# A change to a kernel

A Trainium2 kernel in raw Bass. Each change is traced through the code before it is run; then its result is given, and at the end why.

## The inputs

From the reference program:

~~~python
kernel_name = 'mk_metaformer_d1_conv_nchw256_r4_f57372'
_drawn_inputs = setup_inputs
def setup_inputs(seed: int=0):
    np.random.seed(seed)
    _w = jnp.asarray
    def _rec_inputs():
        import jax
        import jax.numpy as jnp
        _gk = jax.random.key(seed)
        x = -7.109e-05 + 0.9999 * jax.random.normal(jax.random.fold_in(_gk, 1), (16, 64, 32, 32), jnp.float32)
        return x
    x = _rec_inputs()
    def _L0_conv_setup():
        import jax, jax.numpy as jnp
        import numpy as np
        B, C, H, W_ = (16, 64, 32, 32)
        key = jax.random.key(seed)
        k1, k2 = jax.random.split(key)
        x = jax.random.normal(k1, (B, C, H, W_), dtype=jnp.float32)
        Wm = jax.random.normal(k2, (C, C), dtype=jnp.float32) * (1.0 / np.sqrt(C))
        b = jnp.zeros((C,), dtype=jnp.float32)
        return {'x': x, 'W': Wm, 'b': b}
    _L0_conv_all = _L0_conv_setup()
    _L0_conv_in = {k: v for k, v in _L0_conv_all.items() if k in ('W', 'b')}
    del _L0_conv_all
    def _L0_ffn_setup():
        import math
        import jax, jax.numpy as jnp
        import numpy as np
        CAPACITY_FACTOR = 1.25
        key = jax.random.key(seed)
        ks = jax.random.split(key, 5)
        B, L, D, F, E = (8, 2048, 64, 256, 8)
        h = jax.random.normal(ks[0], (B, L, D), dtype=jnp.float32)
        gate_w = jax.random.normal(ks[1], (D, E), dtype=jnp.float32) * 0.02
        gate_b = jnp.zeros((E,), dtype=jnp.float32)
        w1 = jax.random.normal(ks[2], (E, D, F), dtype=jnp.float32) * (1.0 / math.sqrt(D))
        b1 = jnp.zeros((E, F), dtype=jnp.float32)
        w2 = jax.random.normal(ks[3], (E, F, D), dtype=jnp.float32) * (1.0 / math.sqrt(F))
        b2 = jnp.zeros((E, D), dtype=jnp.float32)
        return {'h': h, 'gate_w': gate_w, 'gate_b': gate_b, 'w1': w1, 'b1': b1, 'w2': w2, 'b2': b2}
    _L0_ffn_all = _L0_ffn_setup()
    _L0_ffn_in = {k: v for k, v in _L0_ffn_all.items() if k in ('gate_w', 'gate_b', 'w1', 'b1', 'w2', 'b2')}
    del _L0_ffn_all
    return {'x': x, 'L0_conv_W': _L0_conv_in['W'], 'L0_conv_b': _L0_conv_in['b'], 'L0_ffn_gate_w': _L0_ffn_in['gate_w'], 'L0_ffn_gate_b': _L0_ffn_in['gate_b'], 'L0_ffn_w1': _L0_ffn_in['w1'], 'L0_ffn_b1': _L0_ffn_in['b1'], 'L0_ffn_w2': _L0_ffn_in['w2'], 'L0_ffn_b2': _L0_ffn_in['b2']}
def setup_inputs(seed=0):
    import zlib
    import numpy as np
    out = dict(_drawn_inputs(seed))
    spreads = {'L0_conv_b': (0.0, 0.529),
     'L0_ffn_gate_b': (0.0, 0.1),
     'L0_ffn_b1': (0.0, 0.8),
     'L0_ffn_b2': (0.0, 0.8)}
    factors = {}
    for name, (base, spread) in spreads.items():
        noise = np.random.default_rng([zlib.crc32(name.encode()), seed]).standard_normal(out[name].shape)
        drawn = base * np.exp(spread * noise) if base else spread * noise
        out[name] = jnp.asarray(drawn.astype(out[name].dtype))
    for name, factor in factors.items():
        out[name] = (out[name] * factor).astype(out[name].dtype)
    return out
~~~

## The kernel

This version passes the check below. Parts that the changes do not touch are left out, as marked.

~~~python
import concourse.bass as bass
from concourse import mybir
from contextlib import ExitStack
NB, C, HW = 16, 64, 1024
P = 128
NG = NB // 2
TT = HW // P
S = 2 * TT
E, F = 8, 256
NTOK = NB * HW
CAP = -(-NTOK * 5 // (4 * E))
SLOTS = E * CAP
ROW = C + 2
ST = CAP // P
UT = 4
NU = ST // UT
YG = 4
SIDE = 32
SURE = 1
class Group:
    def __init__(self, loop, offset):
        self.g = 2 * loop + offset
        self.u = offset % 2
        self.half = loop + offset // 2
class Turn:
    def __init__(self, loop, offset, front=True, back=True, ahead=True):
        self.i = 2 * loop + offset
        self.front = Group(loop, offset) if front else None
        self.back = Group(loop, offset - 1) if back else None
        self.ahead = Group(loop, offset + 1) if ahead else None
def unit_at(k, local):
    k, local = k + local // (2 * NU), local % (2 * NU)
    return k, local, 2 * NU * k + local, 2 * k + local // NU, local // NU, local % NU, local % 2
def build(nc, x, conv_w, conv_b, gate_w, gate_b, w1, b1, w2, b2, const, dft, out):
    fp32, bf16, u32, i32 = mybir.dt.float32, mybir.dt.bfloat16, mybir.dt.uint32, mybir.dt.int32
    ALU, ACT, AX = mybir.AluOpType, mybir.ActivationFunctionType, mybir.AxisListType
    slot_rows = nc.dram_tensor("slot_rows", (SLOTS, ROW), fp32, kind="Internal").ap()
    token_out = nc.dram_tensor("token_out", (NTOK, C), fp32, kind="Internal").ap()
    x_rows = x.rearrange("b c h w -> (b c) (h w)")
    out_rows = out.rearrange("b c h w -> (b c) (h w)")
    with ExitStack() as ctx:
        def sb(name, shape, dt=fp32):
            return ctx.enter_context(nc.sbuf_tensor(name, shape, dt))
        def ps(name, shape):
            return ctx.enter_context(nc.psum_tensor(name, shape, fp32))
        def sem(name):
            return ctx.enter_context(nc.semaphore(name))
# ... lines 48 to 53 left out
        ident, centre, before, ones, dft_rows, own_q, scan_keep, e_less_8, token_of = views
# ... lines 55 to 74 left out
        sq1 = sb("sq1", [P, S, C])
        xn = sb("xn", [P, S, C])
        mix = sb("mix", [P, S, C])
        x1 = sb("x1", [P, S, C])
# ... lines 79 to 82 left out
        squares = [sb(f"squares{i}", [P, S]) for i in range(2)]
        variance = [sb(f"variance{i}", [P, S]) for i in range(2)]
        logvar = [sb(f"logvar{i}", [P, S]) for i in range(2)]
        root = [sb(f"root{i}", [P, S]) for i in range(2)]
        newton = [sb(f"newton{i}", [P, S]) for i in range(2)]
        rstd = [sb(f"rstd{i}", [P, S]) for i in range(2)]
        mean_n = sb("mean_n", [P, S])
        col = sb("col", [C, 2])
        colb = sb("colb", [C, 2, P])
        mean_q = sb("mean_q", [P, 4, S])
        row_freq = sb("row_freq", [4 * S, 2 * P])
        cf_exp = sb("cf_exp", [C, 2])
        cf_den = sb("cf_den", [C, 2])
# ... lines 96 to 104 left out
        den = sb("den", [P, S])
        pick = sb("pick", [P, S])
        hot = sb("hot", [P, 2, E, TT])
        run = sb("run", [P, 2, E, TT])
        counts_held = sb("counts_held", [P, E], i32)
        carry = sb("carry", [P, E])
        start = sb("start", [P, 2, E])
        place = sb("place", [P, 2, E, TT])
        own = sb("own", [P, 2, E, TT])
        rank = sb("rank", [P, S])
        slot_f = sb("slot_f", [P, S])
        over = sb("over", [P, S])
        token_f = sb("token_f", [P, S])
# ... lines 118 to 134 left out
        def flat(tile):
            return tile[:].rearrange("p s c -> p (s c)")[:, 0:HW]
        y_in = [x_in[0][:], x_in[1][:], flat(rows[0]), flat(rows[1])]
        o_sb = [flat(mix), flat(sq2), flat(x1), flat(xn)]
        psX = ps("psX", [P, HW])
        psC = ps("psC", [P, HW])
        psD = ps("psD", [P, HW])
        psT = ps("psT", [P, 512])
        psM = ps("psM", [P, 512])
        p_freq = psT[0:4 * S, 0:2 * P]
        p_col = psT[0:C, 256:258]
        p_z = psT[0:C, 258:260]
        p_cf = psT[:, 0:P]
        p_sf = psM[:, 0:C]
        p_log = psM[:, P:2 * P]
        p_base = psD[:, 512:512 + 2 * E]
        p_sum = psD[:, 512 + 2 * E:512 + 3 * E]
        centre_in = sem("centre_in")
        token_counted = sem("token_counted")
        const_in = sem("const_in")
        gw_zero = sem("gw_zero")
        warm_set = sem("warm_set")
        eps_set = sem("eps_set")
# ... lines 158 to 168 left out
        x_loaded = [sem(f"x_loaded{i}") for i in range(2)]
        x_centred = sem("x_centred")
        x_turned = sem("x_turned")
        squared1 = sem("squared1")
        squared2 = sem("squared2")
        xn_done = sem("xn_done")
        mean_done = sem("mean_done")
        col_mm = sem("col_mm")
        col_done = sem("col_done")
        freq_mm = sem("freq_mm")
        freq_done = sem("freq_done")
        cf_mm = sem("cf_mm")
        cf_exp_done = sem("cf_exp_done")
# ... lines 182 to 184 left out
        colb_done = sem("colb_done")
        cf_read = sem("cf_read")
        squares_summed = [sem(f"squares_summed{i}") for i in range(2)]
        log_done = [sem(f"log_done{i}") for i in range(2)]
        root_done = [sem(f"root_done{i}") for i in range(2)]
        mean_split = sem("mean_split")
        x1_done = sem("x1_done")
        x1_kept = sem("x1_kept")
        x1_turned = sem("x1_turned")
        x1T_done = sem("x1T_done")
        x1_centred = sem("x1_centred")
        logits_mm = sem("logits_mm")
        logits_read = sem("logits_read")
        below_done = sem("below_done")
        exp_done = sem("exp_done")
        numbered = sem("numbered")
        run_done = sem("run_done")
        base_mm = sem("base_mm")
        base_read = sem("base_read")
        rows_done = sem("rows_done")
        slots_done = sem("slots_done")
        rows_out = [sem(f"rows_out{i}") for i in range(2)]
        dve_step = sem("dve_step")
        first_slots = sem("first_slots")
        slot_loaded = [sem(f"slot_loaded{i}") for i in range(2)]
# ... lines 210 to 227 left out
        out_turned = sem("out_turned")
        out_added = sem("out_added")
        stored = [sem(f"stored{i}") for i in range(YG)]
        N_CONST = 2 * 16
        N_WEIGHTS = 6 * 16
        N_SETUP = 4
        FIRST_STEPS = 7
        TURN_STEPS = 25
        LAST_STEPS = 18
        SET_STEPS = 4
        A_STEPS = SET_STEPS + FIRST_STEPS + (NG - 1) * TURN_STEPS - 1 + LAST_STEPS
        def wait_past(engine, semaphore, value):
            if not isinstance(value, int) or value > 0:
                engine.wait_ge(semaphore, value)
        def each_turn(engine, body):
            body(Turn(0, 0, back=False))
            body(Turn(0, 1))
            body(Turn(0, 2))
            with engine.Fori(1, NG // 2 - 1) as k:
                for o in range(2):
                    body(Turn(k, 1 + o))
            body(Turn(0, NG - 1, ahead=False))
            body(Turn(0, NG, front=False, ahead=False))
        def each_pair(engine, body):
            body(0, False)
            with engine.Fori(1, E // 2 - 1) as k:
                body(k, False)
            body(E // 2 - 1, True)
        FIRST, OTHERS = slice(0, UT), slice(UT, ST)
        def each_out(engine, body):
            for b in range(YG):
                body(b, 0, b)
            with engine.Fori(1, NG // YG) as k:
                for b in range(YG):
                    body(YG * k + b, k, b)
# ... lines 263 to 280 left out
            def load_x(k, u):
                sp.wait_ge(x_turned, 2 * k + u + 1)
                sp.dma_start(x_in[u][:], x_rows[bass.ds((2 * k + u + 2) * P, P), :]).then_inc(x_loaded[u], 16)
# ... lines 284 to 293 left out
            def load_slots(k, u):
                sp.dma_start(slot_in[u][:], slot_rows[bass.ds((2 * k + u) * CAP, CAP), :]
                             .rearrange("(j p) c -> p j c", p=P)).then_inc(slot_loaded[u], 16)
            def load_weights(k, u):
                e = 2 * k + u
                for a in range(2):
                    sp.dma_start(w1_in[u][a * C:(a + 1) * C, :], w1[bass.ds(e, 1), :, :]
                                 .rearrange("a d f -> (a d) f")).then_inc(w_loaded[u], 16)
                sp.dma_start(w2_in[u][:], w2[bass.ds(e, 1), :, :]
                             .rearrange("a (h f) c -> f (a h) c", h=2)).then_inc(w_loaded[u], 16)
# ... lines 304 to 318 left out
            def load_y(g, u):
                sp.dma_start(y_in[u], token_out[bass.ds(g * S * P, S * P), :]
                             .rearrange("(p j) c -> p (j c)", p=P)).then_inc(y_loaded[u], 16)
# ... lines 322 to 333 left out
        def _(pool):
            nc.gpsimd.iota(token_i[:], pattern=[[1, S]], base=0, channel_multiplier=S).then_inc(token_counted, 1)
            pool.wait_ge(slot_init, E * 16)
            def start(work):
                pool.sem_inc(work, 1)
# ... lines 339 to 342 left out
            def dispatch(T):
                G = T.back
# ... lines 345 to 350 left out
                for s in range(S):
                    pool.indirect_dma_start(
                        out=slot_rows, out_offset=bass.IndirectOffsetOnAxis(ap=slots[G.u][:, s:s + 1], axis=0),
                        in_=rows[G.u][:, s, :], in_offset=None,
                        bounds_check=last_slot, oob_is_err=False).then_inc(rows_out[G.u], 16)
            each_turn(pool, dispatch)
            nc.gpsimd.memset(pool_mark[:], 0.0).then_inc(all_sent, 1)
# ... lines 358 to 362 left out
            def landed(b):
                pool.wait_ge(y_out[b], sent[b])
                pool.sem_inc(y_free, 1)
            def pair(k, last):
                for local in range(2 * NU):
# ... lines 368 to 371 left out
                    def scatter(i):
                        pool.indirect_dma_start(
                            out=token_out, out_offset=bass.IndirectOffsetOnAxis(ap=ids[:, UT * b + i, 1:2], axis=0),
                            in_=ys[b][:, i, :], in_offset=None,
                            bounds_check=last_token, oob_is_err=False).then_inc(y_out[b], 16)
                        if b >= SURE:
                            pool.reg_add(sent[b], sent[b], 16)
# ... lines 379 to 393 left out
        def _(act):
            act.dma_start(kc[:, 0:2 * P], const[:, 0:2 * P]).then_inc(centre_in, 16)
            act.preload_act_table_set("natural_log_exp_and_others")
            def square_ahead(G):
                act.wait_ge(x_centred, G.g + 1)
                wait_past(act, squares_summed[0], G.g)
                nc.scalar.activation(sq1[:].rearrange("p s c -> p (s c)"), psC[:], ACT.Square).then_inc(squared1, 1)
            def rough_root(G, norm):
                act.wait_ge(squares_summed[norm], G.g + 1)
                nc.scalar.activation(logvar[norm][:], squares[norm][:], ACT.Ln, bias=eps[norm][:, 0:1],
                                     scale=1.0 / C).then_inc(log_done[norm], 1)
                act.wait_ge(log_done[norm], G.g + 1)
                nc.scalar.activation(root[norm][:], logvar[norm][:], ACT.Exp, scale=-0.5).then_inc(root_done[norm], 1)
            def a_turn(T):
# ... lines 408 to 413 left out
                if T.front:
                    act.wait_ge(freq_mm, i + 1)
                    nc.scalar.copy(row_freq[:], p_freq).then_inc(freq_done, 1)
                    nc.scalar.activation(cf_exp[:], p_z, ACT.Exp, bias=ncb[:, 0:1], scale=-1.0).then_inc(cf_exp_done, 1)
                    act.wait_ge(cf_col_done, i + 1)
                    nc.scalar.copy(colb[:], cf_col[:].unsqueeze(2).to_broadcast([C, 2, P])).then_inc(colb_done, 1)
                if T.back:
                    act.wait_ge(below_done, i)
                    nc.scalar.activation(expo[:], below[:], ACT.Exp).then_inc(exp_done, 1)
                if T.ahead:
                    square_ahead(T.ahead)
                for half in range(2):
                    if T.front:
                        if half == 0:
                            wait_past(act, x1_kept, i)
                        act.wait_ge(x1_turned, 2 * i + half + 1)
                        nc.scalar.copy(x1T[:, 512 * half:512 * (half + 1)], psT[:]).then_inc(x1T_done, 1)
                    if T.ahead and half == 0:
                        rough_root(T.ahead, 0)
                if T.front:
                    act.wait_ge(x1T_done, 2 * i + 2)
                    nc.scalar.copy(x1T_all[:, bass.ds(i, 1), :].rearrange("p a n -> p (a n)"),
                                   x1T[:]).then_inc(x1_kept, 1)
                    for half in range(2):
                        act.wait_ge(x1_centred, 2 * i + half + 1)
                        wait_past(act, squares_summed[1], i)
                        nc.scalar.activation(sq2[:, 8 * half:8 * half + 8, :].rearrange("p s c -> p (s c)"),
                                             psD[:, 512 * half:512 * (half + 1)], ACT.Square).then_inc(squared2, 1)
            act.wait_ge(eps_set, 2)
            square_ahead(Group(0, 0))
            rough_root(Group(0, 0), 0)
            act.wait_ge(setup_mm, N_SETUP)
            nc.scalar.copy(cgw[:], psM[:, 0:2 * E]).then_inc(setup_done, 1)
            nc.scalar.copy(cwT[:], psM[0:C, 64:64 + C]).then_inc(setup_done, 1)
            nc.scalar.mul(ncb[:], psM[0:C, 128:129], -1.0).then_inc(setup_done, 1)
            nc.scalar.copy(b1_cols[:], psM[:, 256:256 + 2 * E]).then_inc(setup_done, 1)
            each_turn(act, a_turn)
            def flatten(k, u, cols=slice(0, ST)):
                if cols.stop == UT:
                    act.wait_ge(first_slots, 16)
                else:
                    act.wait_ge(slot_loaded[u], 16 * (k + 1))
                wait_past(act, slots_turned, (2 * k + u - 1) * NU)
                nc.scalar.copy(x_flat[u][:, C * cols.start:C * cols.stop].rearrange("p (j c) -> p j c", c=C),
                               slot_in[u][:, cols, 0:C]).then_inc(x_first_flat if cols.stop == UT else x_flat_done, 1)
            def take_turned(k, local):
                k, local, n, e, u, j, w = unit_at(k, local)
                act.wait_ge(slots_turned, n + 1)
                wait_past(act, hid_mm, n - 1)
                nc.scalar.copy(xT[w][:], (psT, psM)[w][:, 0:2 * P]).then_inc(xT_done, 1)
            def relu(k, local):
                k, local, n, e, u, j, w = unit_at(k, local)
                if j == 0:
                    act.wait_ge(b1_done, e + 1)
                act.wait_ge(hid_mm, n + 1)
                wait_past(act, y_mm, n - 1)
                for half in range(2):
                    last = nc.scalar.activation(
                        hid[w][:, half, :, :],
                        (psX, psC)[w][:].rearrange("p (a h n) -> p h a n", a=2, h=2)[:, half, :, :],
                        ACT.Relu, bias=b1_in[u][:, half:half + 1])
                last.then_inc(hid_done, 1)
            def take_y(k, local):
                k, local, n, e, u, j, w = unit_at(k, local)
                act.wait_ge(y_mm, n + 1)
                wait_past(act, y_turned, n - 1)
                nc.scalar.copy(yT[w][:], psD[:, 512 * w:512 * w + 2 * P]).then_inc(yT_done, 1)
            flatten(0, 0, FIRST)
            take_turned(0, 0)
# ... lines 483 to 501 left out
            def store(g, k, b):
                act.wait_ge(out_added, g + 1)
                act.dma_start(out_rows[bass.ds(g * P, P), :], o_sb[b]).then_inc(stored[b], 16)
            each_out(act, store)
        @block.vector
        def _(dve):
# ... lines 508 to 512 left out
            nc.vector.memset(empty_row[:], 1.0).then_inc(empty_set, 1)
            nc.vector.memset(carry[:], 0.0).then_inc(dve_step, 1)
            dve.wait_ge(weights_in, N_WEIGHTS)
            nc.vector.tensor_copy(gb[:], gb8[:].unsqueeze(1).unsqueeze(3)
                                  .to_broadcast([P, 2, E, TT])).then_inc(dve_step, 1)
            dve.wait_ge(centre_in, 16)
            dve.wait_ge(const_in, N_CONST)
# ... lines 520 to 523 left out
            class Steps:
                def __init__(self, base):
                    self.base, self.n = base, 0
                def done(self, instruction):
                    instruction.then_inc(dve_step, 1)
                    self.n += 1
                    return self.n
                def wait(self, n):
                    dve.wait_ge(dve_step, self.base + n)
            def sum_squares(st, i, norm, eps_value):
                nc.vector.tensor_reduce(squares[norm][:], (sq1, sq2)[norm][:], AX.X, ALU.add).then_inc(
                    squares_summed[norm], 1)
                dve.wait_ge(squares_summed[norm], i + 1)
                return st.done(nc.vector.tensor_scalar(variance[norm][:], squares[norm][:], 1.0 / C, eps_value,
                                                       ALU.mult, ALU.add))
            def newton_step(st, i, norm):
                y, q = root[norm][:], newton[norm][:]
                dve.wait_ge(root_done[norm], i + 1)
                st.wait(st.done(nc.vector.tensor_tensor(q, y, y, ALU.mult)))
                st.wait(st.done(nc.vector.scalar_tensor_tensor(q, q, -0.5, variance[norm][:], ALU.mult, ALU.mult)))
                st.wait(st.done(nc.vector.scalar_tensor_tensor(rstd[norm][:], q, 1.5, y, ALU.add, ALU.mult)))
            def over_c(tile):
                return tile.unsqueeze(2).to_broadcast([P, S, C])
            def thc(tile):
                return tile.rearrange("p (t h) c -> p t h c", h=2)
            def ht_e(tile):
                return tile[:].rearrange("p h e t -> p h t e")
            def th(tile):
                return tile[:].rearrange("p (t h) -> p h t", h=2)
            def over_e(tile):
                return th(tile).unsqueeze(2).to_broadcast([P, 2, E, TT])
            def a_turn(T):
                if isinstance(T.i, int) and T.i == 0:
                    st = Steps(SET_STEPS)
                else:
                    st = Steps(SET_STEPS + FIRST_STEPS + TURN_STEPS * (T.i - 1) - (0 if T.front else 1))
                i = T.i
                u = T.back.u if T.back else None
                def normalise():
                    newton_step(st, i, 0)
                    nc.vector.tensor_tensor(xn[:], psC[:].rearrange("p (s c) -> p s c", c=C), over_c(rstd[0][:]),
                                            ALU.mult).then_inc(xn_done, 1)
                    dve.wait_ge(xn_done, i + 1)
                    nc.vector.tensor_reduce(mean_n[:], xn[:], AX.X, ALU.add).then_inc(mean_done, 1)
                    dve.wait_ge(mean_done, i + 1)
                    nc.vector.tensor_tensor(mean_q[:], mean_n[:].unsqueeze(1).to_broadcast([P, 4, S]),
                                            own_q.unsqueeze(2).to_broadcast([P, 4, S]),
                                            ALU.mult).then_inc(mean_split, 1)
                def choose():
                    dve.wait_ge(squared2, 2 * i)
                    sum_squares(st, i - 1, 1, 1e-5)
                    newton_step(st, i - 1, 1)
                    wait_past(dve, rows_out[u], T.back.half * S * 16)
                    nc.vector.tensor_tensor(rows[u][:, :, 0:C], psD[:].rearrange("p (s c) -> p s c", c=C),
                                            over_c(rstd[1][:]), ALU.mult).then_inc(rows_done, 1)
                    dve.wait_ge(logits_mm, i)
                    nc.vector.tensor_tensor(
                        lg[:].rearrange("p h e t -> p t h e"), p_log.rearrange("p (t h e) -> p t h e", t=TT, h=2),
                        rstd[1][:].rearrange("p (t h) -> p t h", h=2).unsqueeze(3).to_broadcast([P, TT, 2, E]),
                        ALU.mult).then_inc(logits_read, 1)
                    nc.vector.tensor_copy(rows[u][:].bitcast(u32)[:, :, C + 1], token_f[:]).then_inc(numbered, 1)
                    dve.wait_ge(logits_read, i)
                    st.wait(st.done(nc.vector.tensor_tensor(lgb[:], lg[:], gb[:], ALU.add)))
                    st.wait(st.done(nc.vector.tensor_reduce(th(top), ht_e(lgb), AX.X, ALU.max)))
                    nc.vector.tensor_tensor(below[:], lgb[:], over_e(top), ALU.subtract).then_inc(below_done, 1)
                def gate():
                    dve.wait_ge(cf_exp_done, i + 1)
                    st.wait(st.done(nc.vector.tensor_scalar(cf_den[:], cf_exp[:], 1.0, None, ALU.add)))
                    nc.vector.reciprocal(cf_col[:], cf_den[:]).then_inc(cf_col_done, 1)
                def number():
                    dve.wait_ge(numbered, i)
                    st.done(nc.vector.tensor_scalar(token_f[:], token_f[:], float(S * P), None, ALU.add))
                    dve.wait_ge(below_done, i)
                    st.wait(st.done(nc.vector.scalar_tensor_tensor(
                        cand[:].rearrange("p h e t -> p (h e t)"), below[:].rearrange("p h e t -> p (h e t)"), 0.0,
                        e_less_8, ALU.is_equal, ALU.mult)))
                    st.wait(st.done(nc.vector.tensor_reduce(th(pick), ht_e(cand), AX.X, ALU.min)))
                    st.wait(st.done(nc.vector.tensor_tensor(hot[:], cand[:], over_e(pick), ALU.is_equal)))
                    nc.vector.tensor_tensor_scan(run[:].rearrange("p h e t -> p (h e t)"), scan_keep,
                                                 hot[:].rearrange("p h e t -> p (h e t)"), 0.0,
                                                 ALU.mult, ALU.add).then_inc(run_done, 1)
                    dve.wait_ge(exp_done, i)
                    st.wait(st.done(nc.vector.tensor_reduce(th(den), ht_e(expo), AX.X, ALU.add)))
                    st.done(nc.vector.reciprocal(rows[u][:, :, C], den[:]))
                def mix_in():
                    dve.wait_ge(sf_mm, i + 1)
                    nc.vector.tensor_tensor(
                        sf_all[:], p_sf.rearrange("p (h q t) -> p h q t", h=2, q=4),
                        own_q.unsqueeze(1).unsqueeze(3).to_broadcast([P, 2, 4, TT]), ALU.mult).then_inc(sf_read, 1)
                    dve.wait_ge(sf_read, i + 1)
                    st.wait(st.done(nc.vector.tensor_reduce(th(sf), sf_all[:].rearrange("p h q t -> p h t q"),
                                                            AX.X, ALU.add)))
                    dve.wait_ge(cf_mm, i + 1)
                    nc.vector.tensor_tensor(
                        thc(mix[:]), p_cf.rearrange("p (h c) -> p h c", h=2).unsqueeze(1).to_broadcast([P, TT, 2, C]),
                        thc(over_c(sf[:])), ALU.add).then_inc(cf_read, 1)
                    dve.wait_ge(cf_read, i + 1)
                    st.wait(st.done(nc.vector.tensor_tensor(mix[:], mix[:], xn[:], ALU.mult)))
                    dve.wait_ge(x_turned, i + 1)
                    wait_past(dve, x1_turned, 2 * i)
                    nc.vector.tensor_tensor(x1[:], mix[:], psX[:].rearrange("p (s c) -> p s c", c=C),
                                            ALU.add).then_inc(x1_done, 1)
                def square_next():
                    dve.wait_ge(squared1, i + 2)
                    sum_squares(st, i + 1, 0, 1e-6)
                def place_rows():
                    dve.wait_ge(base_mm, i)
                    st.wait(st.done(nc.vector.tensor_tensor(
                        start[:], p_base.rearrange("p (h e) -> p h e", h=2),
                        carry[:].unsqueeze(1).to_broadcast([P, 2, E]), ALU.add)))
                    nc.vector.tensor_tensor(carry[:], carry[:], p_sum, ALU.add).then_inc(base_read, 1)
                    st.wait(st.done(nc.vector.tensor_tensor(
                        place[:], run[:], start[:].unsqueeze(3).to_broadcast([P, 2, E, TT]), ALU.add)))
                    st.wait(st.done(nc.vector.tensor_tensor(own[:], place[:], hot[:], ALU.mult)))
                    st.wait(st.done(nc.vector.tensor_reduce(th(rank), ht_e(own), AX.X, ALU.add)))
                    st.done(nc.vector.scalar_tensor_tensor(slot_f[:], pick[:], float(CAP), rank[:], ALU.mult, ALU.add))
                    st.wait(st.done(nc.vector.tensor_scalar(over[:], rank[:], float(CAP), float(1 << 20),
                                                            ALU.is_gt, ALU.mult)))
                    nc.vector.scalar_tensor_tensor(slots[u][:], slot_f[:], float(E * CAP - 1), over[:], ALU.add,
                                                   ALU.add).then_inc(slots_done, 1)
                first = isinstance(i, int) and i in (1, 2)
                if T.front:
                    normalise()
# ... lines 647 to 654 left out
                if T.front:
                    mix_in()
                if T.ahead:
                    square_next()
                if T.back and not first:
                    place_rows()
                assert st.n == (FIRST_STEPS if not T.back else LAST_STEPS if not T.front else
                                TURN_STEPS if T.ahead else TURN_STEPS - 1)
            st = Steps(SET_STEPS - 1)
            dve.wait_ge(squared1, 1)
            st.wait(sum_squares(st, 0, 0, 1e-6))
            each_turn(dve, a_turn)
            nc.vector.tensor_copy(counts_held[:], carry[:]).then_inc(counts_ready, 1)
            dve.wait_ge(b2_in, 16)
            def note(k, u):
                e = 2 * k + u
                dve.wait_ge(slot_loaded[u], 16 * (k + 1))
                for b in range(SURE):
                    wait_past(dve, y_out[b], (e - 1) * UT * 16)
                wait_past(dve, y_free, (e - 1) * (NU - SURE))
                nc.vector.tensor_copy(meta[u][:], slot_in[u][:, :, C:C + 2]).then_inc(meta_done, 1)
            def bias_ahead(k, u):
                nc.vector.tensor_copy(b1_in[u][:], b1_cols[:, bass.ds((2 * k + u) * 2, 2)]).then_inc(b1_done, 1)
            def scaled(k, local, st):
# ... lines 679 to 687 left out
                nc.vector.tensor_tensor(
                    with_b2[:], psD[:, 512 * w + 2 * P:512 * w + 2 * P + UT * C].rearrange("p (i c) -> p i c", c=C),
                    b2_all[:, bass.ds(e, 1), :].to_broadcast([P, UT, C]), ALU.add).then_inc(y_read, 1)
                dve.wait_ge(y_read, n + 1)
                st.wait(st.done(nc.vector.tensor_tensor(
                    y[:], with_b2[:], meta[u][:, UT * j:UT * (j + 1), 0:1].to_broadcast([P, UT, C]), ALU.mult)))
            def guard(k, local, st):
                k, local, n, e, u, j, w = unit_at(k, local)
                y = ys[local % NU]
                nc.vector.tensor_scalar(bad[:], y[:], 0.0, 0.0, ALU.mult, ALU.not_equal)
                nc.vector.tensor_scalar(neg[:], y[:], 0.0, -1e4, ALU.is_lt, ALU.mult)
                st.wait(st.done(nc.vector.tensor_scalar(pos[:], y[:], 0.0, 1e4, ALU.is_gt, ALU.mult)))
                st.wait(st.done(nc.vector.tensor_tensor(edge[:], neg[:], pos[:], ALU.add)))
            def replace(k, local):
                k, local, n, e, u, j, w = unit_at(k, local)
                flat = "p i c -> p (i c)"
                nc.vector.copy_predicated(ys[local % NU][:].rearrange(flat), bad[:].bitcast(u32).rearrange(flat),
                                          edge[:].rearrange(flat)).then_inc(y_done, 1)
# ... lines 706 to 722 left out
            def add_output(g, k, b):
                dve.wait_ge(out_turned, g + 1)
                wait_past(dve, stored[b], k * 16)
                nc.vector.tensor_tensor(
                    o_sb[b].rearrange("q (p t) -> q t p", t=TT),
                    (psX, psC)[b % 2][:].rearrange("q (t p) -> q t p", t=TT),
                    x1T_all[:, bass.ds(g, 1), :].rearrange("q a (t p) -> q (a t) p", t=TT),
                    ALU.add).then_inc(out_added, 1)
            each_out(dve, add_output)
        @block.tensor
        def _(pe):
            def pixels(G):
                return x_in[G.u][:].rearrange("q (p t) -> q t p", t=TT)
            def keep_busy(bank, times):
                for _ in range(times):
                    nc.tensor.matmul(bank[:, 0:4 * P], ident_b[:], ident_b[:].unsqueeze(1).to_broadcast([P, 4, P]),
                                     start=True, stop=True)
            def centre_ahead(G, half):
                if half == 0:
                    pe.wait_ge(x_loaded[G.u], 16 * (G.half + 1))
                    wait_past(pe, xn_done, G.g)
                for t in range(half * TT // 2, (half + 1) * TT // 2):
                    last = nc.tensor.matmul(psC[:, t * P:(t + 1) * P], pixels(G)[:, t, :], centre,
                                            start=True, stop=True)
                if half == 1:
                    last.then_inc(x_centred, 1)
            def turn_x(G):
                wait_past(pe, x1_done, G.g)
                for t in range(TT):
                    last = nc.tensor.transpose(psX[:, t * P:(t + 1) * P], pixels(G)[:, t, :], ident)
                last.then_inc(x_turned, 1)
            def a_turn(T):
                i = T.i
                opening = isinstance(i, int) and i == 0
                early = isinstance(i, int) and i in (1, 2)
                def sum_counts():
                    pe.wait_ge(run_done, i)
                    pe.wait_ge(rows_done, i)
                    counts = run[:].rearrange("p h e t -> p (h e) t")[:, :, TT - 1]
                    nc.tensor.matmul(p_base[:, 0:E], before, counts[:, 0:E], start=True, stop=True)
                    nc.tensor.matmul(p_base[:, E:], before, counts[:, E:], start=True, stop=False)
                    nc.tensor.matmul(p_base[:, E:], ones, counts[:, 0:E], start=False, stop=True)
                    nc.tensor.matmul(p_sum, ones, counts[:, 0:E], start=True, stop=False)
                    nc.tensor.matmul(p_sum, ones, counts[:, E:], start=False, stop=True).then_inc(base_mm, 1)
                if T.front:
                    pe.wait_ge(xn_done, i + 1)
                    wait_past(pe, x1T_done, 2 * i)
                    for h in range(2):
                        last = nc.tensor.matmul(p_col[:, h:h + 1], xn[0:1, h, :], ones[0:1, 0:1], start=True, stop=True)
                    last.then_inc(col_mm, 1)
                if T.back:
                    pe.wait_ge(sf_read, i)
                    for t in range(TT):
                        last = nc.tensor.matmul(p_log[:, t * 2 * E:(t + 1) * 2 * E], x1T[:, t * P:(t + 1) * P], cgw[:],
                                                start=True, stop=True)
                    last.then_inc(logits_mm, 1)
                if T.ahead and not opening:
                    centre_ahead(T.ahead, 0)
                if T.front:
                    pe.wait_ge(mean_split, i + 1)
                    pe.wait_ge(col_done, i + 1)
                    nc.tensor.matmul(p_freq, mean_q[:].rearrange("p q s -> p (q s)"), dft_rows, start=True, stop=True)
                    nc.tensor.matmul(p_z, cwT[:], col[:], start=True, stop=True).then_inc(freq_mm, 1)
                if T.ahead and not opening:
                    centre_ahead(T.ahead, 1)
                if T.front:
                    if early:
                        sum_counts()
                    if not opening:
                        turn_x(T.front)
                    pe.wait_ge(freq_done, i + 1)
                    wait_past(pe, logits_read, i)
                    for a in range(2):
                        last = nc.tensor.matmul(p_sf, row_freq[:, a * P:(a + 1) * P], dft_cols[:, a, :],
                                                start=(a == 0), stop=(a == 1))
                    last.then_inc(sf_mm, 1)
                    pe.wait_ge(colb_done, i + 1)
                    for h in range(2):
                        last = nc.tensor.matmul(p_cf[:, h * C:(h + 1) * C], colb[:, h, :], ident[0:C, 0:C],
                                                start=True, stop=True)
                    last.then_inc(cf_mm, 1)
                if opening:
                    for half in range(2):
                        centre_ahead(T.ahead, half)
                if T.back and not early:
                    sum_counts()
                if T.front:
                    pe.wait_ge(sf_read, i + 1)
                    if not opening and not early:
                        keep_busy(psM, 12)
                    pe.wait_ge(x1_done, i + 1)
                    def turn_half(half):
                        for a in range(TT // 2):
                            t = half * TT // 2 + a
                            last = nc.tensor.transpose(psT[:, a * P:(a + 1) * P],
                                                       x1[:, 2 * t:2 * t + 2, :].rearrange("p s c -> p (s c)"), ident)
                        last.then_inc(x1_turned, 1)
                    def centre_half(half):
                        for t in range(half * TT // 2, (half + 1) * TT // 2):
                            last = nc.tensor.matmul(psD[:, t * P:(t + 1) * P], x1T[:, t * P:(t + 1) * P], centre,
                                                    start=True, stop=True)
                        last.then_inc(x1_centred, 1)
                    turn_half(0)
                    pe.wait_ge(x1T_done, 2 * i + 1)
                    turn_half(1)
                    centre_half(0)
                    wait_past(pe, base_read, i)
                    pe.wait_ge(x1T_done, 2 * i + 2)
                    centre_half(1)
            pe.wait_ge(warm_set, 1)
            for _ in range(9):
                nc.tensor.matmul(psD[:, 0:4 * P], warm[:, 0:P], warm[:], start=True, stop=True)
            pe.wait_ge(centre_in, 16)
            for half in range(2):
# ... lines 837 to 839 left out
            pe.wait_ge(weights_in, N_WEIGHTS)
            nc.tensor.matmul(psM[:, 0:2 * E], centre, gw[:], start=True, stop=True).then_inc(setup_mm, 1)
            nc.tensor.transpose(psM[0:C, 64:64 + C], cw[:], ident[0:C, 0:C]).then_inc(setup_mm, 1)
            nc.tensor.matmul(psM[0:C, 128:129], cb[:], ones[0:1, 0:1], start=True, stop=True).then_inc(setup_mm, 1)
            nc.tensor.transpose(psM[:, 256:256 + 2 * E], b1_rows[:], ident[0:2 * E, 0:2 * E]).then_inc(setup_mm, 1)
            pe.wait_ge(setup_done, N_SETUP)
            pe.wait_ge(ident_ready, 1)
# ... lines 847 to 874 left out
            def down(k, local):
                k, local, n, e, u, j, w = unit_at(k, local)
                pe.wait_ge(hid_done, n + 1)
                wait_past(pe, y_read, n - 1)
                for half in range(2):
                    for a in range(2):
                        last = nc.tensor.matmul(psD[a * C:(a + 1) * C, 512 * w:512 * w + 2 * P], w2_in[u][:, half, :],
                                                hid[w][:, half, a, :], start=(half == 0), stop=(half == 1))
                last.then_inc(y_mm, 1)
            def back(k, local):
                k, local, n, e, u, j, w = unit_at(k, local)
                pe.wait_ge(yT_done, n + 1)
                for i in range(UT // 2):
                    at = 512 * w + 2 * P + i * P
                    last = nc.tensor.transpose(psD[:, at:at + P], yT[w][:, i * P:(i + 1) * P], ident)
                last.then_inc(y_turned, 1)
# ... lines 891 to 920 left out
            def turn_output(g, k, b):
                pe.wait_ge(y_loaded[b], 16 * (k + 1))
                wait_past(pe, out_added, g - 1)
                for t in range(TT):
                    last = nc.tensor.transpose((psX, psC)[b % 2][:, t * P:(t + 1) * P],
                                               y_in[b][:, t * P:(t + 1) * P], ident)
                last.then_inc(out_turned, 1)
            each_out(pe, turn_output)
_INS = ["x", "L0_conv_W", "L0_conv_b", "L0_ffn_gate_w", "L0_ffn_gate_b", "L0_ffn_w1", "L0_ffn_b1", "L0_ffn_w2",
# ... lines 930 to 936 left out
    before = (p[:, None] < p[None, :]).astype(float)
    ones = np.ones((P, P))
# ... lines 939 to 955 left out
def kernel(**inputs):
# ... lines 957 to 963 left out
    for name, a in [(n, inputs[n]) for n in _INS] + [("const", const), ("dft", dft)]:
        a = _np.ascontiguousarray(a)
        arrays[f"in_{name}_dram"] = a
        args.append(nc.dram_tensor(f"in_{name}_dram", a.shape, _mybir.dt.from_np(a.dtype), kind="ExternalInput").ap())
    args.append(nc.dram_tensor("out_dram", (NB, C, 32, 32), _mybir.dt.float32, kind="ExternalOutput").ap())
# ... lines 969 to 972 left out
~~~

## The check

Each version is built for the chip and then run in the instruction-level simulator with its race detector on. The run must end, and the outputs must be finite and agree with the reference within bounds. A version can fail by a data race, a semaphore race, a deadlock, NaN or inf, wrong values, a read of memory that it has not written, or a refusal by the build. The simulator fills memory that was never written with NaN and refuses most reads of bytes that still belong to an earlier tile. The race detector takes semaphore waits and drains, with what follows from them, as order. Queue order serves between TensorE's matmuls and transposes, except in the row-tile case below; on another engine it does not order a compute instruction's write after an earlier compute instruction's read, whatever the distance. It also counts as data races, when nothing orders them, two engines on one PSUM bank and 32-partition quadrant, reads included; two matmuls from different row tiles of one tiling mode into one bank and quadrant; and two Pool instructions in which different Q7 cores both read or both write the same 16 partitions, the cores being counted from each operand's start partition. A wait on an engine's compute instruction covers its earlier compute instructions. Most reads of SBUF or PSUM bytes last written under another tensor's name are refused, padding included.

## Change 1, to the kernel above

~~~diff
--- before.py
+++ after.py
@@ -86,6 +86,7 @@
         root = [sb(f"root{i}", [P, S]) for i in range(2)]
         newton = [sb(f"newton{i}", [P, S]) for i in range(2)]
         rstd = [sb(f"rstd{i}", [P, S]) for i in range(2)]
+        mean_c = sb("mean_c", [P, S])
         mean_n = sb("mean_n", [P, S])
         col = sb("col", [C, 2])
         colb = sb("colb", [C, 2, P])
@@ -172,6 +173,9 @@
         squared1 = sem("squared1")
         squared2 = sem("squared2")
         xn_done = sem("xn_done")
+        half_summed = sem("half_summed")
+        half_squared = sem("half_squared")
+        mean_summed = sem("mean_summed")
         mean_done = sem("mean_done")
         col_mm = sem("col_mm")
         col_done = sem("col_done")
@@ -188,6 +192,7 @@
         log_done = [sem(f"log_done{i}") for i in range(2)]
         root_done = [sem(f"root_done{i}") for i in range(2)]
         mean_split = sem("mean_split")
+        x1_half_done = sem("x1_half_done")
         x1_done = sem("x1_done")
         x1_kept = sem("x1_kept")
         x1_turned = sem("x1_turned")
@@ -200,6 +205,7 @@
         numbered = sem("numbered")
         run_done = sem("run_done")
         base_mm = sem("base_mm")
+        sum_mm = sem("sum_mm")
         base_read = sem("base_read")
         rows_done = sem("rows_done")
         slots_done = sem("slots_done")
@@ -231,7 +237,7 @@
         N_CONST = 2 * 16
         N_WEIGHTS = 6 * 16
         N_SETUP = 4
-        FIRST_STEPS = 7
+        FIRST_STEPS = 8
         TURN_STEPS = 25
         LAST_STEPS = 18
         SET_STEPS = 4
@@ -420,7 +426,7 @@
                 if T.back:
                     act.wait_ge(below_done, i)
                     nc.scalar.activation(expo[:], below[:], ACT.Exp).then_inc(exp_done, 1)
-                if T.ahead:
+                if T.ahead and T.back:
                     square_ahead(T.ahead)
                 for half in range(2):
                     if T.front:
@@ -429,7 +435,12 @@
                         act.wait_ge(x1_turned, 2 * i + half + 1)
                         nc.scalar.copy(x1T[:, 512 * half:512 * (half + 1)], psT[:]).then_inc(x1T_done, 1)
                     if T.ahead and half == 0:
-                        rough_root(T.ahead, 0)
+                        if T.back is None:
+                            square_ahead(T.ahead)
+                        else:
+                            rough_root(T.ahead, 0)
+                if T.ahead and T.back is None:
+                    rough_root(T.ahead, 0)
                 if T.front:
                     act.wait_ge(x1T_done, 2 * i + 2)
                     nc.scalar.copy(x1T_all[:, bass.ds(i, 1), :].rearrange("p a n -> p (a n)"),
@@ -440,7 +451,11 @@
                         nc.scalar.activation(sq2[:, 8 * half:8 * half + 8, :].rearrange("p s c -> p (s c)"),
                                              psD[:, 512 * half:512 * (half + 1)], ACT.Square).then_inc(squared2, 1)
             act.wait_ge(eps_set, 2)
-            square_ahead(Group(0, 0))
+            act.wait_ge(x_centred, 1)
+            squared = sq1[:].rearrange("p s c -> p (s c)")
+            nc.scalar.activation(squared[:, 0:512], psC[:, 0:512], ACT.Square).then_inc(half_squared, 1)
+            act.wait_ge(half_summed, 1)
+            nc.scalar.activation(squared[:, 512:], psC[:, 512:], ACT.Square).then_inc(squared1, 1)
             rough_root(Group(0, 0), 0)
             act.wait_ge(setup_mm, N_SETUP)
             nc.scalar.copy(cgw[:], psM[:, 0:2 * E]).then_inc(setup_done, 1)
@@ -561,14 +576,14 @@
                 u = T.back.u if T.back else None
                 def normalise():
                     newton_step(st, i, 0)
-                    nc.vector.tensor_tensor(xn[:], psC[:].rearrange("p (s c) -> p s c", c=C), over_c(rstd[0][:]),
-                                            ALU.mult).then_inc(xn_done, 1)
-                    dve.wait_ge(xn_done, i + 1)
-                    nc.vector.tensor_reduce(mean_n[:], xn[:], AX.X, ALU.add).then_inc(mean_done, 1)
+                    dve.wait_ge(mean_summed, i + 1)
+                    nc.vector.tensor_tensor(mean_n[:], mean_c[:], rstd[0][:], ALU.mult).then_inc(mean_done, 1)
                     dve.wait_ge(mean_done, i + 1)
                     nc.vector.tensor_tensor(mean_q[:], mean_n[:].unsqueeze(1).to_broadcast([P, 4, S]),
                                             own_q.unsqueeze(2).to_broadcast([P, 4, S]),
                                             ALU.mult).then_inc(mean_split, 1)
+                    nc.vector.tensor_tensor(xn[:], psC[:].rearrange("p (s c) -> p s c", c=C), over_c(rstd[0][:]),
+                                            ALU.mult).then_inc(xn_done, 1)
                 def choose():
                     dve.wait_ge(squared2, 2 * i)
                     sum_squares(st, i - 1, 1, 1e-5)
@@ -618,22 +633,35 @@
                         thc(mix[:]), p_cf.rearrange("p (h c) -> p h c", h=2).unsqueeze(1).to_broadcast([P, TT, 2, C]),
                         thc(over_c(sf[:])), ALU.add).then_inc(cf_read, 1)
                     dve.wait_ge(cf_read, i + 1)
-                    st.wait(st.done(nc.vector.tensor_tensor(mix[:], mix[:], xn[:], ALU.mult)))
+                    dve.wait_ge(xn_done, i + 1)
                     dve.wait_ge(x_turned, i + 1)
                     wait_past(dve, x1_turned, 2 * i)
-                    nc.vector.tensor_tensor(x1[:], mix[:], psX[:].rearrange("p (s c) -> p s c", c=C),
-                                            ALU.add).then_inc(x1_done, 1)
+                    def add_mix(part, done):
+                        st.wait(st.done(nc.vector.tensor_tensor(mix[:, part, :], mix[:, part, :], xn[:, part, :],
+                                                                ALU.mult)))
+                        nc.vector.tensor_tensor(x1[:, part, :], mix[:, part, :],
+                                                psX[:].rearrange("p (s c) -> p s c", c=C)[:, part, :],
+                                                ALU.add).then_inc(done, 1)
+                    if T.back is None:
+                        add_mix(slice(0, S // 2), x1_half_done)
+                        add_mix(slice(S // 2, S), x1_done)
+                    else:
+                        add_mix(slice(0, S), x1_done)
                 def square_next():
                     dve.wait_ge(squared1, i + 2)
                     sum_squares(st, i + 1, 0, 1e-6)
+                    nc.vector.tensor_reduce(mean_c[:], psC[:].rearrange("p (s c) -> p s c", c=C), AX.X,
+                                            ALU.add).then_inc(mean_summed, 1)
                 def place_rows():
                     dve.wait_ge(base_mm, i)
                     st.wait(st.done(nc.vector.tensor_tensor(
                         start[:], p_base.rearrange("p (h e) -> p h e", h=2),
                         carry[:].unsqueeze(1).to_broadcast([P, 2, E]), ALU.add)))
+                    placed = st.done(nc.vector.tensor_tensor(
+                        place[:], run[:], start[:].unsqueeze(3).to_broadcast([P, 2, E, TT]), ALU.add))
+                    dve.wait_ge(sum_mm, i)
                     nc.vector.tensor_tensor(carry[:], carry[:], p_sum, ALU.add).then_inc(base_read, 1)
-                    st.wait(st.done(nc.vector.tensor_tensor(
-                        place[:], run[:], start[:].unsqueeze(3).to_broadcast([P, 2, E, TT]), ALU.add)))
+                    st.wait(placed)
                     st.wait(st.done(nc.vector.tensor_tensor(own[:], place[:], hot[:], ALU.mult)))
                     st.wait(st.done(nc.vector.tensor_reduce(th(rank), ht_e(own), AX.X, ALU.add)))
                     st.done(nc.vector.scalar_tensor_tensor(slot_f[:], pick[:], float(CAP), rank[:], ALU.mult, ALU.add))
@@ -661,6 +689,13 @@
                 assert st.n == (FIRST_STEPS if not T.back else LAST_STEPS if not T.front else
                                 TURN_STEPS if T.ahead else TURN_STEPS - 1)
             st = Steps(SET_STEPS - 1)
+            centred = psC[:].rearrange("p (s c) -> p s c", c=C)
+            dve.wait_ge(x_centred, 1)
+            nc.vector.tensor_reduce(mean_c[:, S // 2:], centred[:, S // 2:, :], AX.X, ALU.add).then_inc(half_summed, 1)
+            dve.wait_ge(half_squared, 1)
+            nc.vector.tensor_reduce(mean_c[:, 0:S // 2], centred[:, 0:S // 2, :], AX.X,
+                                    ALU.add).then_inc(mean_summed, 1)
+            dve.wait_ge(half_summed, 1)
             dve.wait_ge(squared1, 1)
             st.wait(sum_squares(st, 0, 0, 1e-6))
             each_turn(dve, a_turn)
@@ -759,11 +794,13 @@
                     pe.wait_ge(run_done, i)
                     pe.wait_ge(rows_done, i)
                     counts = run[:].rearrange("p h e t -> p (h e) t")[:, :, TT - 1]
-                    nc.tensor.matmul(p_base[:, 0:E], before, counts[:, 0:E], start=True, stop=True)
-                    nc.tensor.matmul(p_base[:, E:], before, counts[:, E:], start=True, stop=False)
-                    nc.tensor.matmul(p_base[:, E:], ones, counts[:, 0:E], start=False, stop=True)
+                    nc.tensor.matmul(p_base, before, counts, start=True, stop=False)
+                    nc.tensor.matmul(p_base[:, E:], ones, counts[:, 0:E], start=False, stop=True).then_inc(base_mm, 1)
                     nc.tensor.matmul(p_sum, ones, counts[:, 0:E], start=True, stop=False)
-                    nc.tensor.matmul(p_sum, ones, counts[:, E:], start=False, stop=True).then_inc(base_mm, 1)
+                    nc.tensor.matmul(p_sum, ones, counts[:, E:], start=False, stop=True).then_inc(sum_mm, 1)
+                if opening:
+                    pe.wait_ge(mean_split, 1)
+                    nc.tensor.matmul(p_freq, mean_q[:].rearrange("p q s -> p (q s)"), dft_rows, start=True, stop=True)
                 if T.front:
                     pe.wait_ge(xn_done, i + 1)
                     wait_past(pe, x1T_done, 2 * i)
@@ -779,9 +816,12 @@
                 if T.ahead and not opening:
                     centre_ahead(T.ahead, 0)
                 if T.front:
-                    pe.wait_ge(mean_split, i + 1)
+                    if not opening:
+                        pe.wait_ge(mean_split, i + 1)
                     pe.wait_ge(col_done, i + 1)
-                    nc.tensor.matmul(p_freq, mean_q[:].rearrange("p q s -> p (q s)"), dft_rows, start=True, stop=True)
+                    if not opening:
+                        nc.tensor.matmul(p_freq, mean_q[:].rearrange("p q s -> p (q s)"), dft_rows,
+                                         start=True, stop=True)
                     nc.tensor.matmul(p_z, cwT[:], col[:], start=True, stop=True).then_inc(freq_mm, 1)
                 if T.ahead and not opening:
                     centre_ahead(T.ahead, 1)
@@ -802,15 +842,17 @@
                                                 start=True, stop=True)
                     last.then_inc(cf_mm, 1)
                 if opening:
-                    for half in range(2):
-                        centre_ahead(T.ahead, half)
+                    centre_ahead(T.ahead, 0)
                 if T.back and not early:
                     sum_counts()
                 if T.front:
                     pe.wait_ge(sf_read, i + 1)
                     if not opening and not early:
                         keep_busy(psM, 12)
-                    pe.wait_ge(x1_done, i + 1)
+                    if opening:
+                        pe.wait_ge(x1_half_done, 1)
+                    else:
+                        pe.wait_ge(x1_done, i + 1)
                     def turn_half(half):
                         for a in range(TT // 2):
                             t = half * TT // 2 + a
@@ -823,6 +865,9 @@
                                                     start=True, stop=True)
                         last.then_inc(x1_centred, 1)
                     turn_half(0)
+                    if opening:
+                        centre_ahead(T.ahead, 1)
+                        pe.wait_ge(x1_done, 1)
                     pe.wait_ge(x1T_done, 2 * i + 1)
                     turn_half(1)
                     centre_half(0)
~~~

### Trace

1. The hunks, in order.
- New SBUF tile `mean_c` [128, 16].
- New semaphores `half_summed`, `half_squared`, `mean_summed`.
- New semaphore `x1_half_done`.
- New semaphore `sum_mm`.
- `FIRST_STEPS` goes from 7 to 8, which moves every `dve_step` base.
- ScalarE turn: `square_ahead` stays early only with `T.back`.
- ScalarE turn 0: `square_ahead` after the first `x1T` copy, `rough_root` after the second.
- ScalarE prologue: `psC` squared in two halves of 512 columns, into `sq1`.
- `normalise`: `mean_n = mean_c * rstd[0]`; the `xn` write moves last.
- `mix_in`: waits `xn_done`; turn 0 writes `x1` in two halves.
- `square_next` reduces `psC` into `mean_c`; `place_rows` waits `base_mm` for `p_base` and `sum_mm` for `p_sum`.
- VectorE prologue: two half reductions of `psC` into `mean_c`.
- `sum_counts`: one wide `p_base` matmul; `base_mm` now rides on the second matmul and `sum_mm` on the fourth. Turn 0 issues `p_freq` first.
- Turn 0 skips the later `p_freq` matmul.
- Turn 0: only `centre_ahead(T.ahead, 0)` early; wait on `x1_half_done`.
- Turn 0: `centre_ahead(T.ahead, 1)` and the `x1_done` wait follow `turn_half(0)`.

2. Partly left out: `a_turn`, constants, `dispatch`, `kernel`, `pair`, `scaled`, `turn`; nothing below depends on those lines.

3. Where do `p_base` and `p_sum` lie? `psD` is [128, 1024] fp32, 4 KiB a partition, two banks. `p_base = psD[:, 512:512 + 2 * E]` is columns 512 to 527, bytes 2048 to 2111. `p_sum = psD[:, 512 + 2 * E:512 + 3 * E]` is columns 528 to 535, bytes 2112 to 2143. The Trainium skill, "PSUM — Partial Sum Buffer", gives a bank as 2 KiB, 512 fp32 values. Both views are therefore in the second bank of `psD`, on all 128 partitions, so all four quadrants.

4. TensorE in `sum_counts`, turn i = 1, after `pe.wait_ge(run_done, 1)` and `pe.wait_ge(rows_done, 1)`:
- M1 writes columns 512 to 527.
- M2 writes 520 to 527, `.then_inc(base_mm, 1)`, so `base_mm` = 1.
- M3 writes 528 to 535.
- M4 writes 528 to 535, `.then_inc(sum_mm, 1)`.
No wait stands between M2 and M3.

5. VectorE in `place_rows`, i = 1: `dve.wait_ge(base_mm, i)`, then the `tensor_tensor` into `start[:]` that reads `p_base`. Is that read ordered against M3 and M4? The wait covers M2 and the earlier instructions, so the read follows M1 and M2 only. `dve.wait_ge(sum_mm, i)` comes two instructions later, after the read. In the other direction, M3 would need a wait on something VectorE increments after the read. The read increments `dve_step`, which the printed TensorE code never waits on, and `base_read` comes after M4 itself. TensorE's `wait_past(pe, base_read, i)` stands before `centre_half(1)`, well after M4.

6. Could an earlier wait of the same turn cover M4? For i = 1 and 2 (`early`), `sum_counts` precedes the `sf_mm` matmuls, and `place_rows` is called from the lines left out, so these two turns are not decided here. For i = 3, `if T.back and not early: sum_counts()` runs after the `cf_mm` increment. VectorE's printed TensorE waits before `place_rows` are `logits_mm` ≥ 3, `sf_mm` ≥ 4, `cf_mm` ≥ 4, `x_turned` ≥ 4, and `x1_turned` ≥ 6; all of those increments precede `sum_counts` of turn 3. `squared1` ≥ 5 leads back to `x_centred` ≥ 5, also issued earlier in the turn. Later TensorE increments (`x1_turned` = 7) reach ScalarE only after `square_ahead`. The same holds for i = 4 to 7, and for i = 8, which has no front at all.

7. So from turn 3 at the latest, VectorE's read of columns 512 to 527 and TensorE's writes of columns 528 to 535 share a bank and quadrant with nothing ordering them. The same PSUM page reports the collision on trn2 even for disjoint columns of one bank, and the check counts it as a data race. Before the change `base_mm` rode on the last of the five matmuls, which covered all of them.

8. Accumulation flags. M1 has `start=True` and sets the bits of columns 512 to 527. M2 has `start=False` and adds onto 520 to 527. M3's `start=True` clears bits but leaves data, and `p_base` is complete by then. M4 adds onto what M3 wrote. `counts` is [128, 16] with step 8 and matches the 16 columns of `p_base`. The values equal the old ones. Whether the builder objects to `stop=False` on columns 512 to 519 is not visible; the Trainium skill says only that the last flag has no hardware effect.

9. Step counts. Turn 0: `newton_step` 3, `gate` 1, `sf` reduce 1, two `add_mix` 2, `square_next` 1, which gives 8 = `FIRST_STEPS`. `place_rows` keeps its six steps, so 25 and 18 stand. Turn 1 has base 4 + 8 = 12. `st.wait(placed)` waits on the number `done` returned, ahead of the read of `place`.

10. Prologue banks of `psC`. ScalarE reads bank 0 after `x_centred` ≥ 1, while VectorE reads s = 8 to 15, columns 512 up, bank 1. VectorE then waits `half_squared` for bank 0, and ScalarE waits `half_summed` for bank 1. Neither first access waits for `half_summed` or `half_squared`, so no cycle forms. `squared1` ≥ 1 covers both Square halves. Both halves of `mean_c` are written before `dve.wait_ge(mean_summed, 1)`.

11. `mean_c` in later turns. `square_next` of turn i waits `squared1` ≥ i + 2, so ScalarE's read of `psC` is done and `x_centred` ≥ i + 2 is implied. It raises `mean_summed` to i + 2, the value turn i + 1 waits for. The overwrite follows `dve.wait_ge(mean_done, i + 1)`, which closes the earlier read. The next TensorE write of `psC` waits `xn_done` ≥ i + 2, and that later VectorE instruction covers the reduce. Turn 7 has no ahead and turn 8 no front, so 8 increments meet 8 waits.

12. Turn 0 order. TensorE: `turn_half(0)` after `x1_half_done` reads `x1[:, 0:8]`, disjoint from the second half being written. `centre_ahead` half 1 then gives `x_centred` = 2, which ScalarE's moved `square_ahead` needs. `turn_half(1)` needs `x1_done` ≥ 1 and `x1T_done` ≥ 1, both produced before that. ScalarE's second copy precedes `rough_root`, which waits on `square_next`. No cycle. The early `p_freq` write and the `p_col` writes share `psT` on one engine; the reader of `p_col` is not printed and would follow `col_mm`, which covers `p_freq`.

13. Forecast. The counts and the new waits close, and the values are unchanged. The fault found is structural: the `p_base` read released by `base_mm` after M2 is unordered against M3 and M4 in the same bank, on every schedule, by turn 3 at the latest. A refusal over the open group in step 8 has no support in the printed lines. The version should fail with a PSUM bank conflict reported as a data race.

Verdict before the run: it fails with a data race (chance of passing: 4 in 100).

### Result

The version failed with a data race.

~~~text
PsumBankConflict: PSUM bank conflict (core 0): DVE READ(psD) and the earlier PE WRITE(psD) both use PSUM bank 5, partitions 0-31, and nothing orders them: the earlier instruction is PE instruction #85 and engine DVE is only synchronized with PE instructions through #83.
Prior Instruction I-3156 :  PE Matmult out=[dt.float32@psD_set+528:[[1024, 128], [1, 8]]] in=[dt.float32@run_set+71:[[128, 128], [8, 8]], dt.float32@kc_set+384:[[1044, 128], [1, 128]]] start_tensor_calc=False stop_tensor_calc=True tile_size=(128, 128) tile_position=(0, 0)  update:S[sum_mm]++1
Current Instruction I-1827 : DVE TensorTensor wait:S[base_mm]>=1 out=[dt.float32@start_set:[[16, 128], [1, 16]]] in=[dt.float32@psD_set+512:[[1024, 128], [1, 16]], dt.float32@carry_set:[[8, 128], [0, 2], [1, 8]]] op=AluOpType.add  update:S[dve_step]++1
~~~

## Trying a fix

Steps 5 and 7 found this fault. PE #83 is the `base_mm` matmul; #85 is the `sum_mm` matmul writing `psD` column 528 on. The VectorE read at column 512 waits only `base_mm` ≥ 1. The read needs `sum_mm` too; `psX` to `psM` fill all eight banks.

~~~diff
--- before.py
+++ after.py
@@ -655,4 +655,5 @@
                 def place_rows():
                     dve.wait_ge(base_mm, i)
+                    dve.wait_ge(sum_mm, i)
                     st.wait(st.done(nc.vector.tensor_tensor(
                         start[:], p_base.rearrange("p (h e) -> p h e", h=2),
@@ -660,5 +661,4 @@
                     placed = st.done(nc.vector.tensor_tensor(
                         place[:], run[:], start[:].unsqueeze(3).to_broadcast([P, 2, E, TT]), ALU.add))
-                    dve.wait_ge(sum_mm, i)
                     nc.vector.tensor_tensor(carry[:], carry[:], p_sum, ALU.add).then_inc(base_read, 1)
                     st.wait(placed)
~~~

With `sum_mm` ≥ i ahead of the read, all four matmuls of `sum_counts` precede both VectorE reads of that bank. No wait stands between the two increments on TensorE, so the earlier wait adds no cycle, and no `dve_step` count moves. What remains is the group opened with `stop=False` on columns 512 to 519, and any later conflict that the first failure hid. The other new bank accesses, in `psC` and `psT`, look ordered, so a pass is likely. Chance of passing: 87 in 100.

The patched version passed the check.

The run confirms that ordering M3 and M4 ahead of the `start` read removes the conflict, and no second fault appeared; the patched version was not run on a chip. The patch cures the fault. It gives up the early release of the `p_base` read: `base_mm` now adds nothing to `sum_mm`. Moving `.then_inc(base_mm, 1)` to the fourth matmul and dropping `sum_mm` would mend it equally.

## Why change 1 failed

The rule is in the check and in the Trainium skill, "PSUM — Partial Sum Buffer": two engines may not use one bank and quadrant at once, even at disjoint columns. In the original kernel `base_mm` rode on the last of five matmuls and covered them all.

A chip is exposed too: by that page an overlap raises `PSUM_COLLISION`, status 1004, and the reader can get wrong data, here slot offsets. How often the accesses overlap: not run.

The trace in hindsight. The forecast before the first run was right. Steps 3 to 5 decided it: one bank, and a wait covering M1 and M2 only.

Step 1, "moves every `dve_step` base", is false: `Steps(SET_STEPS)` of turn 0 stays 4 and the prologue's stays 3. Step 2, "nothing below depends on those lines", is false: step 6 left turns 1 and 2 open because of them, and step 12 guessed the wait of the unprinted `p_col` reader.

The message's `base_mm>=1` settles step 6: the conflict comes in turn 1. Step 8's doubt over `stop=False` is settled for the build and the simulator: the patched version keeps that line and passes.

To carry over. When a semaphore increment moves to an earlier matmul of a run, work out the bank and quadrant of every later matmul's output. If one shares them with what the released engine reads or writes, even at disjoint columns, either the wait must cover that matmul too or TensorE must wait for that access before it issues the matmul.
